# A change to a kernel

A Trainium2 kernel in raw Bass. Each change is traced through the code before it is run; then its result is given, and at the end why.

## The inputs

From the reference program:

~~~python
kernel_name = 'mk_perceiver_d2_seqx_r4_09e98b'
~~~

The reference program's inputs, by name, type and shape:

~~~text
x: float32 [8, 64, 256]
ctx_1024: float32 [8, 1024, 256]
fside_Bx16xSxS2_0: float32 [8, 16, 64, 1024]
L0_xattn_Wq: float32 [256, 256]
L0_xattn_Wk: float32 [256, 256]
L0_xattn_Wv: float32 [256, 256]
L0_xattn_Wo: float32 [256, 256]
L0_xattn_W1: float32 [1024, 256]
L0_xattn_b1: float32 [1024]
L0_xattn_W2: float32 [256, 1024]
L0_xattn_b2: float32 [256]
L0_xattn_g1: float32 [256]
L0_xattn_be1: float32 [256]
L0_xattn_g2: float32 [256]
L0_xattn_be2: float32 [256]
L0_attn_Ww: float32 [256, 256]
L0_attn_Wr: float32 [256, 256]
L0_attn_decay: float32 [4]
L0_attn_log_alpha: float32 [4]
L0_ffn_Wg: float32 [8, 256, 1024]
L0_ffn_Wu: float32 [8, 256, 1024]
L0_ffn_Wd: float32 [8, 1024, 256]
L1_xattn_Wq: float32 [256, 1024]
L1_xattn_Wkv: float32 [256, 2048]
L1_xattn_Wout: float32 [1024, 256]
L1_xattn_bout: float32 [256]
L1_attn_W_qkv: float32 [768, 256]
L1_attn_W_proj: float32 [256, 256]
L1_attn_b_proj: float32 [256]
L1_attn_ln_gamma: float32 [256]
L1_attn_ln_beta: float32 [256]
L1_attn_spatial_centers: float32 [256, 2]
L1_ffn_Wr: float32 [8, 256]
L1_ffn_br: float32 [8]
L1_ffn_W1: float32 [8, 1024, 256]
L1_ffn_b1: float32 [8, 1024]
L1_ffn_W2: float32 [8, 256, 1024]
L1_ffn_b2: float32 [8, 256]
~~~

## The kernel

This version passes the check below. Parts that the changes do not touch are left out, as marked.

~~~python
import numpy as np
import concourse.bass as bass
from concourse import mybir
from concourse.alu_op_type import AluOpType as ALU
F32 = mybir.dt.float32
F32R = mybir.dt.float32r
ACT = mybir.ActivationFunctionType
AX = mybir.AxisListType
P = 128
B, S, D = 8, 64, 256
TOK = B * S
NT = TOK // P
KC = D // P
KEYS = 1024
KT = KEYS // P
# ... lines 16 to 22 stand in the diff
XH, XD = 16, 64
GRP, GI = 8, 8
GM = KEYS // S
EPS = 1e-5
BIG = 1e30
def const_layout():
    p = np.arange(P)[:, None]
    c = np.arange(P)[None, :]
    c8 = np.arange(8)[None, :]
    i, j = np.arange(S)[None, :], p % S
    parts = {
# ... lines 34 to 36 left out
        "pick64": (p % 64 == np.arange(64)[None, :]),
        "half2": ((p % 32) // DK == np.arange(2)[None, :]),
        "group": np.where(p % GI == c % GI, 0.0, -BIG),
        "upper": i > j,
        "dist": np.where(i > j, i - j, 0),
        "low0": (j % 2 == 1) & (i == j - 1),
# ... lines 43 to 55 stand in the diff
        parts[f"up{k}"] = (i // (2 * s) == j // (2 * s)) & (i // s % 2 == 1) & (j // s % 2 == 0)
    at, where, cols = 0, {}, []
    for name, a in parts.items():
        a = np.asarray(a, np.float32)
        where[name] = (at, at + a.shape[1])
        at += a.shape[1]
# ... lines 62 to 66 left out
TILES = [("T", 4, 0), ("T", 4, 1), ("T", 5, 0), ("T", 5, 1), ("K", 2), ("T", 6, 1), ("T", 6, 0), ("T", 7, 1),
# ... lines 68 to 74 left out
    if tile[0] == "T" and tile[1] >= 4:
        return b - 1
    return b
class Chain:
    def __init__(self, eng, sem):
        self.eng, self.sem, self.base, self.n = eng, sem, 0, 0
    def add(self, ins):
        self.n += 1
        return ins.then_inc(self.sem, 1)
    def sync(self):
        self.eng.wait_ge(self.sem, self.base + self.n)
    def step(self, ins):
        self.add(ins)
        self.sync()
    def enter(self, i, per):
        self.before, self.per = self.base + self.n, per
        self.base, self.n = i * per + self.before, 0
    def leave(self, times):
        assert self.n == self.per, self.n
        self.base, self.n = self.before + times * self.per, 0
def perceiver(nc, A, out):
    sems = {}
    def sem(name):
        if name not in sems:
            sems[name] = nc.alloc_semaphore(name)
        return sems[name]
    def sb(name, *shape):
        return nc.alloc_sbuf_tensor(name, [P, *shape], F32)
# ... lines 103 to 117 stand in the diff
    PS = nc.alloc_psum_tensor("PS", [P, 8, 512], F32)
    def C(name):
        a, b = CONST_AT[name]
        return consts[:, a:b]
    class Carve:
        def __init__(self, at=0):
            self.at = at
        def __call__(self, *shape):
            n = int(np.prod(shape))
            v = arena[:, self.at:self.at + n]
            self.at += n
            assert self.at <= 36000, self.at
            if len(shape) == 1:
                return v
            names = "abcd"[:len(shape)]
            return v.rearrange(f"p ({' '.join(names)}) -> p {' '.join(names)}",
                               **{k: s for k, s in zip(names[1:], shape[1:])})
    def carve_r(carve, name, *shape):
        carve.at += -(arena_base // 4 + carve.at) % 8
        t = nc.alloc_sbuf_tensor_at(name, [P, *shape], F32R, offset=arena_base + 4 * carve.at)
        carve.at += int(np.prod(shape))
        assert carve.at <= 36000, carve.at
        return t
    def wide(ap):
        return ap.bitcast(F32)
    def bank(n, k=1):
        return PS[:, n:n + k, :].rearrange("p a b -> p (a b)")
    def bcast(ap, axis, shape):
        return ap.unsqueeze(axis).to_broadcast([ap.shape[0], *shape])
# ... lines 147 to 159 left out
    ca.at = after_w
# ... lines 161 to 179 left out
    MT, IT, T, TT, X = (cb(MH, NT, S) for _ in range(5))
# ... lines 181 to 195 left out
    after_wo1 = cd.at
    wq1, wkT1 = cd(KC, FF), cd(FC, D)
    hT_flat = hT[:].rearrange("p a b -> p (a b)")
# ... lines 199 to 201 left out
    after_ub = cd.at
    Ub0 = [Ub[:, 0], tmp_tok[:].rearrange("p a b -> p (a b)").rearrange("p (g n) -> p g n", g=GRP)]
    Z, PTx = cd(2, 4, P), cd(2, 4, P)
    qs1 = cd(2, TOK)
    mx1, rs1, ri1 = cd(2, 4), cd(2, 4), cd(2, 4)
# ... lines 207 to 245 stand in the diff
    def ln_dve(dve, ch, k, src, dst, signal=None):
        ch.sync()
        for t in range(NT):
# ... lines 249 to 259 left out
    def ln_act(act, k):
        act.wait_ge(sem("ln_var"), NT * k + 1)
        act.activation(std, mv[:, :, 1], ACT.Sqrt, bias=eps).then_inc(sem("ln_std"), 1)
# ... lines 263 to 270 left out
    def warm(pe, b, n):
        for _ in range(n):
            pe.matmul(PS[:, b, 0:D], C("ident"), consts[:, 0:D], start=True, stop=True)
    def tr_dve(dve, k, dst, b0=0, affine=None):
        dve.wait_ge(sem("tr_ps"), 2 * k - 1)
        if affine:
            dve.tensor_scalar(dst[:, 0], bank(b0), cols[:, 0:1], cols[:, 2:3], ALU.mult,
                              ALU.add).then_inc(sem("tr_sb"), 1)
        else:
            dve.tensor_copy(dst[:, 0], bank(b0)).then_inc(sem("tr_sb"), 1)
    def tr_act(act, k, dst, b0=0, affine=None):
        act.wait_ge(sem("tr_ps"), 2 * k)
        if affine:
            act.activation(dst[:, 1], bank(b0 + 1), ACT.Identity, scale=cols[:, 1:2],
                           bias=cols[:, 3:4]).then_inc(sem("tr_sb"), 1)
        else:
            act.copy(dst[:, 1], bank(b0 + 1)).then_inc(sem("tr_sb"), 1)
    def split_act(act, k, b0=0):
        act.wait_ge(sem("tr_ps"), 2 * k)
        for kc in range(KC):
            act.copy(xnT_h[:, kc], bank(b0 + kc)).then_inc(sem("tr_h"), 1)
    def split_dve(dve, n, b0=0):
        for kc in range(KC):
            dve.wait_ge(sem("tr_h"), 2 * n + kc - 1)
# ... lines 295 to 317 left out
    with nc.Block() as block:
        @block.sync
        def _(sp):
            sp.dma_start(x_tok[:], A["x"].rearrange("(t p) d -> p t d", p=P)).then_inc(sem("in_x"), 16)
            sp.dma_start(consts[:], A["consts"]).then_inc(sem("in_const"), 16)
            def w_in(dst, src, s):
                sp.dma_start(dst, src.rearrange("(k p) n -> p k n", p=P)).then_inc(sem(s), 16)
# ... lines 325 to 327 left out
            def context_in(b, first=False):
                if not first:
                    sp.wait_ge(sem("a_cl"), b * 2)
# ... lines 331 to 333 left out
            def bias_in(b, u, first=False):
                if not first:
                    for g in range(2):
                        sp.wait_ge(sem(f"a_tps{g}"), b * 8 + u - 7)
# ... lines 338 to 353 left out
            sp.wait_ge(sem("a_wkv"), 1)
            w_in(wo0, A["wo0"], "in_wo0")
            sp.wait_ge(sem("a_ot"), 2 * B + 1)
# ... lines 357 to 360 left out
            sp.wait_ge(sem("a2_o"), 2)
            with sp.Fori(0, NEXP // 2) as i:
                for e2 in range(2):
                    sp.wait_ge(sem("c_wl"), i * 16 + 8 * e2 + 8)
# ... lines 365 to 367 left out
            sp.wait_ge(sem("c_dn"), 4 + 8 * NEXP)
# ... lines 369 to 372 left out
            with sp.Fori(0, B // 2) as i:
                for j in range(2):
                    b = i * 2 + j
                    sp.wait_ge(sem("d_sim"), b * 2 + 1)
# ... lines 377 to 379 left out
                    sp.wait_ge(sem("d_w"), b * 4 + 1)
                    settle(sp)
                    sp.dma_start(ctxG[j], A["ctxG"][bass.ds(b, 1)].rearrange("a p g n -> p (a g) n"))\
                      .then_inc(sem(f"d_ctxG{j}"), 16)
            for dc in range(KC):
# ... lines 385 to 390 stand in the diff
            sp.wait_ge(sem("x_tok"), 6)
            sp.dma_start(out.rearrange("(t p) d -> p t d", p=P), x_tok[:]).then_inc(sem("stored"), 16)
            sp.wait_ge(sem("stored"), 16)
        @block.gpsimd
        def _(pool):
            def context(b, i, first=False):
# ... lines 397 to 400 left out
                for ki in range(KC):
                    pool.tensor_copy(ctx_h[i][:, ki], ctxT0[:, ki]).then_inc(sem("a_ch"), 1)
                context_low(b, i)
            def context_low(b, i):
                for ki in range(KC):
                    pool.wait_ge(sem("a_ch"), b * 2 + ki + 1)
# ... lines 407 to 425 left out
            pool.dma_start(cols[:], A["cols"]).then_inc(sem("in_vecs"), 16)
            pool.dma_start(vecs[:], A["vecs"].partition_broadcast(P)).then_inc(sem("in_vecs"), 16)
            def masked(name):
                return bcast(C(name), 1, (NT, S))
            for h in range(MH):
                pool.wait_ge(sem("b_t"), h + 1)
                pool.tensor_tensor(TT[:, h], MT[:, h], masked("up0"), ALU.mult).then_inc(sem("b_pool"), 1)
                pool.wait_ge(sem("b_pool"), 2 * h + 1)
                pool.tensor_tensor(TT[:, h], masked("pick64"), TT[:, h], ALU.subtract).then_inc(sem("b_pool"), 1)
# ... lines 435 to 442 left out
            pool.wait_ge(sem("d_ue0"), 2 * FC)
            def grouped(i, j):
# ... lines 445 to 447 left out
                pool.tensor_copy(Ub0[j].rearrange("p g (h i) -> p g h i", i=GI),
                                 U[:, 0, :, bass.ds(b * S, S)].rearrange("p h (g i) -> p g h i", i=GI))\
                    .then_inc(sem("d_ub0"), 1)
            pool.wait_ge(sem("d_ub0"), 1)
            grouped(0, 1)
            with pool.Fori(1, B // 2) as i:
# ... lines 454 to 460 stand in the diff
                        pool.wait_ge(sem("e_y"), 1)
                    else:
                        pool.wait_ge(sem("e_yown"), 4 * i + n)
                    pool.tensor_tensor(pair(y_tok, i), pair(y_tok, i), vec(v), ALU.mult if n == 0 else ALU.add)\
                        .then_inc(sem("e_yown"), 1)
# ... lines 466 to 478 stand in the diff
            pe.sem_inc(sem("d_w"), 5)
            pe.sem_inc(sem("d_t"), 2)
            pe.sem_inc(sem("c_dn"), 4)
            pe.wait_ge(sem("in_const"), 16)
            tr_pe(pe, 1, xn_tok)
# ... lines 484 to 490 left out
            def tile_free(b, *tile, first=False, last_batch=False, tail=False):
                at, early = TILES.index(tile), False
                while True:
                    at -= 3
                    if at < 0:
                        if early:
                            return
                        at, early = at + len(TILES), True
# ... lines 499 to 546 left out
                n = tile_bank("T", u, g)
# ... lines 548 to 551 left out
            def weighted(b, kc):
                if kc == 0:
                    pe.wait_ge(sem("a_vev"), b * 4 + 4)
                for g in range(2):
                    pe.wait_ge(sem(f"a_tev{g}"), b * 8 + 4 * kc + 4)
                pe.wait_ge(sem("a_ot"), b * 2 + kc + 1)
# ... lines 558 to 643 left out
            halves = [slice(0, S), slice(S, P)]
# ... lines 645 to 707 left out
            def down(i, s, start=False, stop=False):
                pe.wait_ge(sem("c_hl"), i * 16 + s + 1)
                for t in range(NT):
                    tk = slice(t * P, (t + 1) * P)
                    last = mm3(pe, PS[:, 4 + t, 0:D], (h_h[:, s % 4, tk], h_l[:, s % 4, tk]),
                               (w_h[:, s % 4, 4 * P:], w_l[:, s % 4, 4 * P:]), start, stop)
                last.then_inc(sem("c_dn"), 1)
# ... lines 715 to 772 left out
            def sums(i, j):
# ... lines 774 to 780 left out
                for hf in range(2):
                    pe.wait_ge(sem("d_te"), b * 2 + hf + 1)
                    for dc in range(KC):
# ... lines 784 to 788 left out
                        last.then_inc(sem("d_w"), 1)
# ... lines 790 to 801 left out
            for c in range(FC):
# ... lines 803 to 809 left out
                last.then_inc(sem("d_o"), 1)
            pe.wait_ge(sem("d_oe"), FC)
            tok_mm(pe, hT, wo1, 2, sem("d_out"))
# ... lines 813 to 861 left out
            def weighted(t):
                def at(kc):
                    return kc * D + (t % 2) * P
                for kc in range(KC):
                    for j in range(4):
                        pe.matmul(PS[32 * j:32 * j + 32, 2 * (t // 2) + 1, at(kc):at(kc) + P], C("pair32"),
                                  PT[:, t, 2 * j + kc, :], start=True, stop=True)
                for kc in range(KC):
                    for b2 in range(2):
# ... lines 871 to 877 stand in the diff
            turned(1)
            turned(2)
# ... lines 880 to 888 left out
            for t in range(NT):
# ... lines 890 to 894 left out
                if t % 2:
                    last.then_inc(sem("e_out"), 1)
# ... lines 897 to 901 left out
            for t in range(NT):
                for ki in range(KC):
                    last = pe.matmul(PS[:, 2, t * NEXP:(t + 1) * NEXP], xnT[:, ki, t * P:(t + 1) * P],
# ... lines 905 to 911 stand in the diff
            pe.matmul(counts(0, NT), C("earlier"), chose(0, NT), start=False, stop=False)
            for back in range(1, NT + 1):
                last = pe.matmul(counts(back, NT + 1), C("ones"), chose(0, NT + 1 - back), start=False,
                                 stop=back == NT)
# ... lines 916 to 978 stand in the diff
            ln_act(act, 1)
            def context(ki):
                act.wait_ge(sem("a_ctx_in"), 16)
                act.copy(ctx_h[0][:, ki], ctxT0[:, ki]).then_inc(sem("a_ch"), 1)
            tr_act(act, 1, xnT)
            act.wait_ge(sem("in_wkv0"), 32)
            act.copy(wk_h[:], wk0).then_inc(sem("a_wkvh"), 1)
            act.copy(wv_h[:], wv0).then_inc(sem("a_wkvh"), 1)
            context(0)
            context(1)
            for mo in range(KC):
                act.wait_ge(sem("a_qps"), mo + 1)
                act.mul(qT0[:, mo], bank(2 + mo), DK ** -0.5).then_inc(sem("a_qsb"), 1)
            for mo in range(KC):
                act.wait_ge(sem("a_qsb"), mo + 1)
                act.copy(q_h[:, mo], qT0[:, mo]).then_inc(sem("a_qh"), 1)
# ... lines 995 to 1010 left out
                act.copy(pT[:, u % 4, 4:8, :].rearrange("p a b -> p (a b)"), bank(tile_bank("T", u, 1)))\
# ... lines 1012 to 1084 left out
            for k in range(1, LEVELS):
                for h in range(MH):
                    act.wait_ge(sem("b_x"), 4 * (k - 1) + h + 1)
                    act.copy(X[:, h].rearrange("p a b -> p (a b)"), PS[:, h, 0:NT * S]).then_inc(sem("b_xsb"), 1)
            for i in range(2):
                act.wait_ge(sem("b_vn"), i + 1)
                act.copy(two(vnew, i), bank(4 + i)).then_inc(sem("b_vnsb"), 1)
            tr_act(act, 5, aT)
            ln_act(act, 5)
            def weights(i, s):
# ... lines 1095 to 1097 left out
                act.copy(w_h[:, s % 4, :], stage[s // 8 % 2][:, s % 8, :]).then_inc(sem("c_wh"), 1)
            def experts(i, last_two=False):
                for s in range(16):
# ... lines 1101 to 1106 left out
                    act.copy(h_h[:, s % 4, :], hm[:, s % 2, :]).then_inc(sem("c_hh"), 1)
# ... lines 1108 to 1122 left out
            for c in range(FC):
                if c + 1 < FC:
                    queries(c + 1)
                for h2 in range(2):
                    act.wait_ge(sem("d_u1"), 2 * c + h2 + 1)
                    act.copy(U[:, 1, 2 * c + h2, :], bank(3 + 2 * h2)).then_inc(sem("d_ue1"), 1)
            act.wait_ge(sem("d_ue0"), 2 * FC)
# ... lines 1130 to 1138 left out
            def transposed(b):
                for hf in range(2):
                    act.wait_ge(sem("d_t"), b * 2 + hf + 3)
                    act.copy(PTx[:, hf].rearrange("p a b -> p (a b)"), bank(2 + hf)).then_inc(sem("d_te"), 1)
            def summed(b):
                for hf in range(2):
                    act.wait_ge(sem("d_w"), b * 4 + hf * 2 + 7)
# ... lines 1146 to 1155 left out
            for c in range(FC):
                act.wait_ge(sem("d_o"), c + 1)
                act.copy(hT[:, c, :], bank(c % 2)).then_inc(sem("d_oe"), 1)
# ... lines 1159 to 1163 left out
            act.mul(qTe[:, 0], bank(4), DK ** -0.5).then_inc(sem("e_qsb"), 1)
            act.wait_ge(sem("e_qk"), 3)
            act.mul(qTe[:, 1], bank(6), DK ** -0.5).then_inc(sem("e_qsb"), 1)
            act.wait_ge(sem("e_qk"), 4)
# ... lines 1168 to 1177 stand in the diff
                z = Ze[:, t].rearrange("p a b -> p (a b)")
                act.activation(z, z, ACT.Exp).then_inc(sem("e_e"), 1)
            def turned(t):
# ... lines 1181 to 1189 left out
            exps(3)
            turned(2)
            act.wait_ge(sem("e_t"), 7)
# ... lines 1193 to 1231 stand in the diff
            dve.sem_inc(sem("a_ot"), 1)
            dve.sem_inc(sem("d_z"), 2)
            dve.sem_inc(sem("d_we0"), 2)
# ... lines 1235 to 1240 left out
            ln_dve(dve, ch, 1, x_tok, xn_tok, sem("tr_src"))
            tr_dve(dve, 1, xnT)
            def key(b, n):
                c = slice((n % 2) * 512, (n % 2 + 1) * 512)
                dve.wait_ge(sem("a_kh"), b * 4 + n + 1)
                dve.tensor_tensor(kT_l[:, n // 2, c], bank(tile_bank("K", n)), wide(kT_h[:, n // 2, c]),
                                  ALU.subtract).then_inc(sem("a_kl"), 1)
# ... lines 1248 to 1252 left out
            def inverse(b, kc):
                dve.wait_ge(sem("a_exp"), b * 8 + 4 * kc + 4)
                ch.step(dve.reciprocal(rinv0, rsum0[:, 4 * kc:4 * kc + 4]))
                dve.tensor_tensor(rdiag, bcast(rinv0, 2, (4, 32)), bcast(C("pair32"), 1, (4, 32)),
                                  ALU.mult).then_inc(sem("a_rl"), 1)
            def outputs(b, kc):
                dve.wait_ge(sem("a_pv"), b * 2 + kc + 1)
# ... lines 1260 to 1280 left out
                dve.tensor_copy(pT[:, u % 4, 0:4, :].rearrange("p a b -> p (a b)"), bank(tile_bank("T", u, 0)))\
# ... lines 1282 to 1391 left out
            blocks = lambda b: PS[:, b, 0:NT * S].rearrange("p (t c) -> p t c", t=NT)
# ... lines 1393 to 1450 left out
            ln_dve(dve, ch, 6, x_tok, xn_tok, sem("tr_src"))
# ... lines 1452 to 1477 left out
            def summed(b):
                for hf in range(2):
                    dve.wait_ge(sem("d_w"), b * 4 + hf * 2 + 6)
# ... lines 1481 to 1484 left out
            dve.wait_ge(sem("d_ue1"), 2 * FC)
# ... lines 1486 to 1502 left out
            for i in range(2):
                dve.wait_ge(sem("d_out"), i + 1)
# ... lines 1505 to 1508 left out
            ln_dve(dve, ch, 7, x_tok, xn_tok, sem("tr_src"))
            tr_dve(dve, 8, xnT)
            ln_stats(dve, ch, xn_tok, range(NT))
            ln_dve(dve, ch, 8, xn_tok, y_tok).then_inc(sem("e_y"), 1)
# ... lines 1513 to 1522 stand in the diff
                    .rearrange("p j (c k) -> p j c k", k=S)
                m4 = mxe[:, t].rearrange("p (j c) -> p j c", j=4)
                dve.wait_ge(sem("e_s"), 2 * (t // 2) + 2)
                ch.step(dve.reduce_max(m4, s4, axis=AX.X))
                dve.tensor_tensor(Ze[:, t].rearrange("p (j c) k -> p j c k", j=4), s4, bcast(m4, 3, (4, 4, S)),
                                  ALU.subtract).then_inc(sem("e_z"), 1)
            def output(n):
# ... lines 1530 to 1533 left out
                dve.tensor_tensor(aT[:, :, tk], num, rie[:, :, tk], ALU.mult).then_inc(sem("e_a"), 1)
# ... lines 1535 to 1541 left out
            for i in range(2):
                dve.wait_ge(sem("e_out"), i + 1)
# ... lines 1544 to 1547 left out
            ln_dve(dve, ch, 9, x_tok, xn_tok, sem("tr_src"))
            tr_dve(dve, 9, xnT)
            dve.wait_ge(sem("f_log"), 1)
            router_b = bcast(vecs[:, V_RBR, 0:NEXP], 1, (NT, NEXP))
            ch.step(dve.tensor_tensor(logit, PS[:, 2, 0:NT * NEXP].rearrange("p (t e) -> p t e", t=NT), router_b,
                                      ALU.add))
            ch.step(dve.reduce_max(top, logit, axis=AX.X))
# ... lines 1555 to 1619 stand in the diff
            ch.sync()
            dve.sem_inc(sem("x_tok"), 1)
def kernel(**inputs):
# ... lines 1623 to 1656 left out
    A, sent = {}, {}
    for k, v in arrays.items():
        v = np.ascontiguousarray(v)
        sent[f"in_{k}"] = v
        A[k] = nc.dram_tensor(f"in_{k}", v.shape, mybir.dt.from_np(v.dtype), kind="ExternalInput").ap()
# ... lines 1662 to 1665 left out
~~~

## The check

Each version is built for the chip and then run in the instruction-level simulator with its race detector on. The run must end, and the outputs must be finite and agree with the reference within bounds. A version can fail by a data race, a semaphore race, a deadlock, NaN or inf, wrong values, a read of memory that it has not written, or a refusal by the build. The simulator fills memory that was never written with NaN and refuses most reads of bytes that still belong to an earlier tile.

## Change 1, to the kernel above

~~~diff
--- before.py
+++ after.py
@@ -16,7 +16,9 @@
 H, DK = 16, 16
 FF, FC = 1024, 8
 NEXP = 8
-NB = NT + NEXP - 1
+BLK = 64
+OVER = TOK // BLK - 1
+PAIRS = NEXP // 2 + (OVER + 1) // 2
 ROW1 = KC * FF + FC * D + FC
 MH, MD = 4, 64
 LEVELS = 6
@@ -43,13 +45,14 @@
         "first": np.broadcast_to(8.0 - c8, (P, 8)),
         "ones": np.ones((P, P)),
         "earlier": (p < c),
-        "column": np.broadcast_to(c, (P, P)),
+        "column": np.broadcast_to(np.arange(2 * P), (P, 2 * P)),
         "row": p,
-        "full": np.broadcast_to(P * np.arange(NT), (P, NT)),
-        "before": np.broadcast_to((P * (c8.T > c8)).reshape(1, -1), (P, NEXP * NEXP)),
-        "upto": np.broadcast_to((P * (c8.T >= c8)).reshape(1, -1), (P, NEXP * NEXP)),
-        "block": np.broadcast_to(P * np.arange(NB), (P, NB)),
-        "slot": p + P * np.arange(NB),
+        "base": np.broadcast_to(BLK * c8, (P, NEXP)),
+        "full": np.broadcast_to(BLK * np.arange(1, OVER + 1), (P, OVER)),
+        "before": np.broadcast_to((BLK * (c8.T > c8)).reshape(1, -1), (P, NEXP * NEXP)),
+        "upto": np.broadcast_to((BLK * (c8.T >= c8)).reshape(1, -1), (P, NEXP * NEXP)),
+        "block": np.broadcast_to(BLK * np.arange(OVER), (P, OVER)),
+        "slot": np.where(np.arange(PAIRS) < PAIRS - 1, p + P * np.arange(PAIRS), p % BLK + P * np.arange(PAIRS)),
     }
     for k in range(LEVELS):
         s = 2 ** k
@@ -103,15 +106,20 @@
     consts = sb("consts", CONST.shape[1])
     x_tok = sb("x_tok", NT, D)
     xn_tok = sb("xn_tok", NT, D)
+    y_tok_at = nc.sbuf_base
     y_tok = sb("y_tok", NT, D)
+    tmp_tok_at = nc.sbuf_base
     tmp_tok = sb("tmp_tok", NT, D)
     xnT = sb("xnT", KC, TOK)
+    aT_at = nc.sbuf_base
     aT = sb("aT", KC, TOK)
     vecs = sb("vecs", NVEC, D)
     cols = sb("cols", 12 + 2 * MH)
     small = sb("small", 256)
     hT = sb("hT", FC, TOK)
+    xnT_h_at = nc.sbuf_base
     xnT_h = nc.alloc_sbuf_tensor("xnT_h", [P, KC, TOK], F32R)
+    xnT_l_at = nc.sbuf_base
     xnT_l = nc.alloc_sbuf_tensor("xnT_l", [P, KC, TOK], F32R)
     arena_base = nc.sbuf_base
     arena = sb("arena", 36000)
@@ -207,39 +215,47 @@
     ce = Carve()
     qTe = ce(KC, TOK)
     kz = ce(KC, 2, TOK)
-    Ze = ce(NT, H, S)
     PT = ce(NT, H // 2, P)
-    mxe, rie = ce(NT, H), ce(KC, TOK)
-    assert ce.at <= after_wo1
+    mxe = ce(NT, H)
+    Ze = hT_flat.rearrange("p (t h k) -> p t h k", t=NT, h=H)
+    rie = tmp_tok[:].rearrange("p a b -> p (a b)").rearrange("p (k n) -> p k n", k=KC)
+    after_e = ce.at
     ce = Carve(after_wo1)
     wqkv, wproj = ce(KC, 3 * D), ce(KC, D)
-    ce.at = after_wo1 + 2 * KC * FF
-    vpair = ce(B, H // 2, 2, DK)
-    assert ce.at <= after_ub
-    cf = Carve()
-    wblk = cf(3, ROW1)
-    wf1 = [wblk[:, j, 0:KC * FF].rearrange("p (k n) -> p k n", k=KC) for j in range(3)]
-    wf2 = [wblk[:, j, KC * FF:KC * FF + FC * D].rearrange("p (k n) -> p k n", k=FC) for j in range(3)]
-    bf1 = [wblk[:, j, KC * FF + FC * D:] for j in range(3)]
+    vpair = [nc.alloc_sbuf_tensor_at(f"vpair{n}", [P, B // 2, H // 2, 2, DK], F32, offset=at)
+             for n, at in enumerate((xnT_h_at, xnT_l_at))]
+    assert after_e + 3 * ROW1 <= after_wo1 and 36000 - 3 * ROW1 >= ce.at
+    homes = [36000 - (3 - n) * ROW1 for n in range(3)] + [after_e + n * ROW1 for n in range(3)]
+    homes += [0, 36000 - 4 * ROW1]
+    assert after_e + 3 * ROW1 <= homes[7]
+    wblk = [arena[:, at:at + ROW1] for at in homes]
+    wf1 = [w[:, 0:KC * FF].rearrange("p (k n) -> p k n", k=KC) for w in wblk]
+    wf2 = [w[:, KC * FF:KC * FF + FC * D].rearrange("p (k n) -> p k n", k=FC) for w in wblk]
+    bf1 = [w[:, KC * FF + FC * D:] for w in wblk]
+    cf = Carve(ROW1)
     wrt, b2f = cf(KC, NEXP), cf(D)
     logit, eq8, oh8 = cf(NT, NEXP), cf(NT, NEXP), cf(NT, NEXP)
     top = cf(NT)
-    ohT8 = cf(TOK)
-    over, blocks8 = cf(NEXP, NT), cf(NEXP)
+    over, blocks8 = cf(NEXP, OVER), cf(NEXP)
     ends3, ends, starts3, starts = cf(NEXP, NEXP), cf(NEXP), cf(NEXP, NEXP), cf(NEXP)
-    ended, owner, owner_row = cf(NB, NEXP), cf(NB), cf(NB)
-    place3, place = cf(NT, NEXP), cf(NT)
-    rel_place = cf(NB, NT)
+    ended, owner, owner_row = cf(OVER, NEXP), cf(OVER), cf(OVER)
+    rank3, rank, beyond = cf(NT, NEXP), cf(NT), cf(NT)
+    base3, base, start3, start = cf(NT, NEXP), cf(NT), cf(NT, NEXP), cf(NT)
+    first_place, place, rel_place = cf(NT), cf(NT), cf(3, NT)
     placed = cf(NT, P)
-    placeT = cf(TOK)
-    xg = cf(KC, P)
-    hb = cf(FC, P)
-    xn_h, xn_l = carve_r(cf, "xn_h", NT, D), carve_r(cf, "xn_l", NT, D)
-    pick = carve_r(cf, "pick", 3, NT, P)
-    pickT = carve_r(cf, "pickT", 3, TOK)
     yb_h, yb_l = carve_r(cf, "yb_h", D), carve_r(cf, "yb_l", D)
-    rows = nc.alloc_sbuf_tensor_at("rows", [P, NB], mybir.dt.int32, offset=arena_base + 4 * cf.at)
-    cf(NB)
+    rows = nc.alloc_sbuf_tensor_at("rows", [P, OVER], mybir.dt.int32, offset=arena_base + 4 * cf.at)
+    cf(OVER)
+    assert cf.at <= after_e
+    hb = hT_flat[:, 0:FC * P].rearrange("p (c n) -> p c n", c=FC)
+    xg = hT_flat[:, FC * P:FC * P + KC * 2 * P].rearrange("p (k n) -> p k n", k=KC)
+    ohT8, placeT = hT_flat[:, 2048:2048 + TOK], hT_flat[:, 2560:2560 + TOK]
+    def by_tile(ap):
+        return ap.rearrange("p a b -> p (a b)").rearrange("p (t d) -> p t d", t=NT)
+    xn_h, xn_l = by_tile(xnT_h[:]), by_tile(xnT_l[:])
+    pick = [nc.alloc_sbuf_tensor_at(f"pick{g}", [P, NT, 2 * P], F32R, offset=at)
+            for g, at in enumerate((y_tok_at, tmp_tok_at))]
+    pickT = nc.alloc_sbuf_tensor_at("pickT", [P, 2, TOK], F32R, offset=aT_at)
     def ln_stats(dve, ch, src, tiles):
         for t in tiles:
             ch.add(dve.bn_stats(stats[:, t, :], src[:, t, :]))
@@ -385,6 +401,19 @@
                 sp.wait_ge(sem(f"d_u{dc}"), 2 * FC)
             w_in(wqkv, A["wqkv"], "in_wqkv")
             w_in(wproj, A["wproj"], "in_wqkv")
+            def expert_in(e):
+                sp.dma_start(wblk[e], A["wf"][e * P:(e + 1) * P]).then_inc(sem(f"f_w{e // 2}"), 16)
+            sp.wait_ge(sem("d_w"), 4 * B + 5)
+            for e in (0, 1, 2):
+                expert_in(e)
+            sp.wait_ge(sem("d_o"), FC)
+            for e in (3, 4):
+                expert_in(e)
+            sp.wait_ge(sem("d_out"), 2)
+            expert_in(5)
+            sp.wait_ge(sem("e_out"), 2)
+            for e in (6, 7):
+                expert_in(e)
             sp.wait_ge(sem("x_tok"), 5)
             w_in(wrt, A["wrt"], "in_wrt")
             sp.dma_start(b2f[0:NEXP], A["b2f"]).then_inc(sem("in_wrt"), 16)
@@ -454,7 +483,8 @@
                 grouped(i, 0)
                 grouped(i, 1)
             pool.wait_ge(sem("d_w"), 4 * B + 5)
-            pool.memset(vpair, 0.0).then_inc(sem("e_set"), 1)
+            for n in range(2):
+                pool.memset(vpair[n][:], 0.0).then_inc(sem("e_set"), 1)
             for i in range(2):
                 for n, v in enumerate((V_LNG, V_LNB, V_BPROJ)):
                     if n == 0:
@@ -466,13 +496,12 @@
                 pool.wait_ge(sem("e_yown"), 4 * i + 3)
                 pool.tensor_tensor(pair(x_tok, i), pair(x_tok, i), pair(y_tok, i), ALU.add)\
                     .then_inc(sem("e_yown"), 1)
-            pool.wait_ge(sem("f_rows"), 1)
-            for k in range(NB):
-                if k >= 3:
-                    pool.wait_ge(sem("f_dn"), k - 2)
-                pool.indirect_dma_start(wblk[:, k % 3, :], None, A["wf"],
-                                        bass.IndirectOffsetOnAxis(ap=rows[:, k:k + 1], axis=0))\
-                    .then_inc(sem(f"f_w{k % 3}"), 16)
+            pool.wait_ge(sem("f_routed"), 4)
+            for o in range(OVER):
+                pool.wait_ge(sem("f_dn"), o // 2 + 1)
+                pool.indirect_dma_start(wblk[o], None, A["wf"],
+                                        bass.IndirectOffsetOnAxis(ap=rows[:, o:o + 1], axis=0))\
+                    .then_inc(sem(f"f_o{o // 2}"), 16)
         @block.tensor
         def _(pe):
             pe.sem_inc(sem("d_sim"), 3)
@@ -871,7 +900,7 @@
                         b = 2 * t + b2
                         for j in range(4):
                             last = pe.matmul(PS[32 * j:32 * j + 32, 2 * (t // 2), at(kc) + b2 * S:at(kc) + (b2 + 1) * S],
-                                             vpair[:, b, 4 * kc + j].rearrange("p h d -> p (h d)"),
+                                             vpair[b // 4][:, b % 4, 4 * kc + j, :, :].rearrange("p h d -> p (h d)"),
                                              PT[:, t, 2 * j + kc, b2 * S:(b2 + 1) * S], start=True, stop=True)
                 last.then_inc(sem("e_o"), 1)
             turned(0)
@@ -905,7 +934,7 @@
                                      wrt[:, ki, :], start=ki == 0, stop=ki == KC - 1)
             last.then_inc(sem("f_log"), 1)
             warm(pe, 7, 4)
-            pe.wait_ge(sem("f_oh8"), 1)
+            pe.wait_ge(sem("f_routed"), 1)
             counts = lambda a, b: PS[:, 4, a * NEXP:b * NEXP]
             chose = lambda a, b: oh8[:, a:b, :].rearrange("p t e -> p (t e)")
             pe.matmul(counts(0, NT + 1), zero8, C("column")[:, 0:(NT + 1) * NEXP], start=True, stop=False)
@@ -916,63 +945,72 @@
             last.then_inc(sem("f_count"), 1)
             for t in range(NT):
                 last = pe.transpose(PS[0:NEXP, 3, t * P:(t + 1) * P], oh8[:, t, :], C("ident"))
-            last.then_inc(sem("f_oht"), 1)
-            warm(pe, 7, 10)
-            def gather(k, j):
-                pe.wait_ge(sem("f_pick"), k + 1)
+            last.then_inc(sem("f_count"), 1)
+            warm(pe, 7, 5)
+            def gather(g):
+                pe.wait_ge(sem("f_pick"), g + 1)
                 for kc in range(KC):
                     for t in range(NT):
                         for part in (xn_h, xn_l):
-                            last = pe.matmul(PS[:, 0, kc * P:(kc + 1) * P], part[:, t, kc * P:(kc + 1) * P],
-                                             pick[:, j, t, :], start=t == 0 and part is xn_h,
+                            last = pe.matmul(PS[:, 0, kc * 2 * P:(kc + 1) * 2 * P], part[:, t, kc * P:(kc + 1) * P],
+                                             pick[g % 2][:, t, :], start=t == 0 and part is xn_h,
                                              stop=t == NT - 1 and part is xn_l)
                 last.then_inc(sem("f_x"), 1)
-            def scatter(k, j, last_block=False):
-                pe.wait_ge(sem("f_yl"), k + 1)
-                pe.wait_ge(sem("f_pickT"), k + 1)
+            def scatter(p, last_pair=False):
+                pe.wait_ge(sem("f_yl"), p + 1)
+                pe.wait_ge(sem("f_pickT"), p + 1)
                 for t in range(NT):
                     for part in (yb_h, yb_l):
                         last = pe.matmul(PS[:, 6 + t // 2, (t % 2) * D:(t % 2 + 1) * D],
-                                         pickT[:, j, t * P:(t + 1) * P], part[:], start=False,
-                                         stop=last_block and t % 2 == 1 and part is yb_l)
+                                         pickT[:, p % 2, t * P:(t + 1) * P], part[:], start=False,
+                                         stop=last_pair and t % 2 == 1 and part is yb_l)
                 return last
-            def step(i, j, first=False, last_step=False):
-                k = i * 3 + j
-                pe.wait_ge(sem(f"f_w{j}"), i * 16 + 16)
-                pe.wait_ge(sem("f_xg"), k + 1)
+            def up(p, blocks):
+                pe.wait_ge(sem(f"f_w{p}" if p < 4 else f"f_o{p - 4}"), 16 * len(blocks))
+                pe.wait_ge(sem("f_xg"), p // 2 + 1)
                 for c in range(FC):
-                    for ki in range(KC):
-                        last = pe.matmul(PS[:, 1 + c // 4, (c % 4) * P:(c % 4 + 1) * P],
-                                         wf1[j][:, ki, c * P:(c + 1) * P], xg[:, ki, :],
-                                         start=ki == 0, stop=ki == KC - 1)
+                    for n, e in enumerate(blocks):
+                        tok = slice((p % 2) * P + n * BLK, (p % 2) * P + (n + 1) * BLK)
+                        at = n * 4 * BLK + (c % 4) * BLK
+                        for ki in range(KC):
+                            for r in halves:
+                                last = pe.matmul(PS[r, 1 + c // 4, at:at + BLK],
+                                                 wf1[e][:, ki, c * P + r.start:c * P + r.stop], xg[:, ki, tok],
+                                                 start=ki == 0, stop=ki == KC - 1)
                     if c % 4 == 3:
                         last.then_inc(sem("f_upd" if c // 4 else "f_upa"), 1)
-                if not first:
-                    scatter(k - 1, (j + 2) % 3)
-                if not last_step:
-                    gather(k + 1, (j + 1) % 3)
-                for c in range(FC):
-                    pe.wait_ge(sem("f_hd" if c // 4 else "f_ha"), k * 4 + c % 4 + 1)
-                    last = pe.matmul(PS[:, 5, 0:D], hb[:, c, :], wf2[j][:, c, :], start=c == 0, stop=c == FC - 1)
+            def down(p, blocks):
+                if len(blocks) == 2:
+                    for c in range(FC):
+                        pe.wait_ge(sem("f_hd" if c // 4 else "f_ha"), 8 * p + 2 * (c % 4) + 2)
+                        for n, e in enumerate(blocks):
+                            last = pe.matmul(PS[halves[n], 5, 0:D], hb[:, c, n * BLK:(n + 1) * BLK], wf2[e][:, c, :],
+                                             start=c == 0, stop=c == FC - 1)
+                else:
+                    for c in range(FC):
+                        pe.wait_ge(sem("f_hd" if c // 4 else "f_ha"), 8 * p + c % 4 + 1)
+                        last = pe.matmul(PS[halves[c % 2], 5, 0:D], hb[:, c, 0:BLK], wf2[blocks[0]][:, c, :],
+                                         start=c < 2, stop=c >= FC - 2)
                 last.then_inc(sem("f_dn"), 1)
-            pe.wait_ge(sem("f_xnl"), 1)
-            gather(0, 0)
-            pe.wait_ge(sem("f_placed"), 1)
-            pe.matmul(bank(4), C("ones"), placed.rearrange("p a b -> p (a b)"), start=True, stop=True)\
-              .then_inc(sem("f_place"), 1)
-            pe.wait_ge(sem("f_ohs"), 1)
+            pe.wait_ge(sem("f_routed"), 2)
+            gather(0)
+            pe.wait_ge(sem("f_turned"), 1)
             for t in range(NT):
                 pe.matmul(PS[:, 6 + t // 2, (t % 2) * D:(t % 2 + 1) * D], ohT8[0:NEXP, t * P:(t + 1) * P],
                           b2f[0:NEXP], start=t % 2 == 0, stop=False)
-            step(0, 0, first=True)
-            step(0, 1)
-            step(0, 2)
-            with pe.Fori(1, NB // 3) as i:
-                for j in range(3):
-                    step(i, j)
-            step(NB // 3, 0)
-            step(NB // 3, 1, last_step=True)
-            scatter(NB - 1, 1, last_block=True).then_inc(sem("f_done"), 1)
+            for p in range(PAIRS):
+                blocks = [e for e in (p % 4 * 2, p % 4 * 2 + 1) if p < 4 or e < OVER]
+                up(p, blocks)
+                if p == 0:
+                    pe.wait_ge(sem("f_routed"), 3)
+                    pe.matmul(bank(4), C("ones"), placed.rearrange("p a b -> p (a b)"), start=True, stop=True)\
+                      .then_inc(sem("f_place"), 1)
+                else:
+                    scatter(p - 1)
+                if p % 2 and p < PAIRS - 1:
+                    gather(p // 2 + 1)
+                down(p, blocks)
+            scatter(PAIRS - 1, last_pair=True).then_inc(sem("f_done"), 1)
         @block.scalar
         def _(act):
             act.sem_inc(sem("d_we1"), 2)
@@ -1168,10 +1206,10 @@
             for h2 in range(2):
                 last = act.activation(kz[:, 1, h2, :], bank(7), ACT.Copy, scale=half2[:, h2:h2 + 1])
             last.then_inc(sem("e_ksb"), 1)
-            act.wait_ge(sem("e_set"), 1)
+            act.wait_ge(sem("e_set"), 2)
             for n in range(2):
                 act.wait_ge(sem("e_v"), n + 1)
-                act.copy(vpair[0:S, 4 * n:4 * n + 4, :, 0, :],
+                act.copy(vpair[n][0:S, :, :, 0, :],
                          PS[0:S, n, :].rearrange("p (b g d) -> p b g d", b=4, d=DK)).then_inc(sem("e_vsb"), 1)
             def exps(t):
                 act.wait_ge(sem("e_z"), t + 1)
@@ -1193,39 +1231,29 @@
             act.copy(PT[:, 3, 0:4, :].rearrange("p a b -> p (a b)"), bank(6)).then_inc(sem("e_te3"), 1)
             ln_act(act, 9)
             tr_act(act, 9, xnT)
-            act.copy(xn_h[:].rearrange("p a b -> p (a b)"), xn_tok[:].rearrange("p a b -> p (a b)"))\
-               .then_inc(sem("f_xnh"), 1)
-            act.wait_ge(sem("f_oht"), 1)
-            act.copy(ohT8[0:NEXP], PS[0:NEXP, 3, :]).then_inc(sem("f_ohs"), 1)
-            def tokens(k):
-                act.wait_ge(sem("f_x"), k + 1)
-                act.copy(xg.rearrange("p a b -> p (a b)"), PS[:, 0, 0:KC * P]).then_inc(sem("f_xg"), 1)
-            def result(k):
-                act.wait_ge(sem("f_dn"), k + 1)
+            act.copy(xn_h, xn_tok[:]).then_inc(sem("f_xnh"), 1)
+            act.wait_ge(sem("f_count"), 2)
+            act.copy(ohT8[0:NEXP], PS[0:NEXP, 3, :]).then_inc(sem("f_turned"), 1)
+            def tokens(g):
+                act.wait_ge(sem("f_x"), g + 1)
+                act.copy(xg.rearrange("p a b -> p (a b)"), bank(0)).then_inc(sem("f_xg"), 1)
+            tokens(0)
+            for p in range(PAIRS):
+                blocks = [e for e in (p % 4 * 2, p % 4 * 2 + 1) if p < 4 or e < OVER]
+                act.wait_ge(sem(f"f_w{p}" if p < 4 else f"f_o{p - 4}"), 16 * len(blocks))
+                act.wait_ge(sem("f_upa"), p + 1)
+                for c in range(4):
+                    for n, e in enumerate(blocks):
+                        at = n * 4 * BLK + c * BLK
+                        act.activation(hb[:, c, n * BLK:(n + 1) * BLK], PS[:, 1, at:at + BLK], ACT.Relu,
+                                       bias=bf1[e][:, c:c + 1]).then_inc(sem("f_ha"), 1)
+                if p == 0:
+                    act.wait_ge(sem("f_place"), 1)
+                    act.copy(placeT, bank(4)).then_inc(sem("f_turned"), 1)
+                if p % 2 and p < PAIRS - 1:
+                    tokens(p // 2 + 1)
+                act.wait_ge(sem("f_dn"), p + 1)
                 act.copy(yb_h[:], PS[:, 5, 0:D]).then_inc(sem("f_yh"), 1)
-            def step(i, j, first=False, last_step=False):
-                k = i * 3 + j
-                if not first:
-                    result(k - 1)
-                act.wait_ge(sem(f"f_w{j}"), i * 16 + 16)
-                act.wait_ge(sem("f_upa"), k + 1)
-                for c in range(4):
-                    act.activation(hb[:, c, :], PS[:, 1, c * P:(c + 1) * P], ACT.Relu, bias=bf1[j][:, c:c + 1])\
-                       .then_inc(sem("f_ha"), 1)
-                if not last_step:
-                    tokens(k + 1)
-            tokens(0)
-            act.wait_ge(sem("f_place"), 1)
-            act.copy(placeT, bank(4)).then_inc(sem("f_placeT"), 1)
-            step(0, 0, first=True)
-            step(0, 1)
-            step(0, 2)
-            with act.Fori(1, NB // 3) as i:
-                for j in range(3):
-                    step(i, j)
-            step(NB // 3, 0)
-            step(NB // 3, 1, last_step=True)
-            result(NB - 1)
         @block.vector
         def _(dve):
             ch = Chain(dve, sem("dve_own"))
@@ -1513,10 +1541,10 @@
             dve.wait_ge(sem("e_qk"), 2)
             dve.tensor_tensor(kz[:, 0], bcast(bank(5), 1, (2, TOK)), bcast(C("half2"), 2, (2, TOK)),
                               ALU.mult).then_inc(sem("e_ksb"), 1)
-            dve.wait_ge(sem("e_set"), 1)
+            dve.wait_ge(sem("e_set"), 2)
             for n in range(2):
                 dve.wait_ge(sem("e_v"), n + 1)
-                dve.tensor_copy(vpair[S:P, 4 * n:4 * n + 4, :, 1, :],
+                dve.tensor_copy(vpair[n][S:P, :, :, 1, :],
                                 PS[S:P, n, :].rearrange("p (b g d) -> p b g d", b=4, d=DK)).then_inc(sem("e_vsb"), 1)
             def scores(t):
                 s4 = PS[:, 4 * (1 - t // 2):4 * (1 - t // 2) + 4, (t % 2) * D:(t % 2 + 1) * D]\
@@ -1555,65 +1583,65 @@
             ch.step(dve.tensor_tensor(eq8, logit, bcast(top, 2, (NT, NEXP)), ALU.is_equal))
             ch.step(dve.tensor_tensor(eq8, eq8, bcast(C("first"), 1, (NT, NEXP)), ALU.mult))
             ch.step(dve.reduce_max(top, eq8, axis=AX.X))
-            dve.tensor_tensor(oh8, eq8, bcast(top, 2, (NT, NEXP)), ALU.is_equal).then_inc(sem("f_oh8"), 1)
+            dve.tensor_tensor(oh8, eq8, bcast(top, 2, (NT, NEXP)), ALU.is_equal).then_inc(sem("f_routed"), 1)
+            dve.wait_ge(sem("f_routed"), 1)
+            ch.step(dve.tensor_tensor(base3, oh8, bcast(C("base"), 1, (NT, NEXP)), ALU.mult))
+            ch.step(dve.reduce_sum(base, base3, axis=AX.X))
             dve.wait_ge(sem("f_xnh"), 1)
-            dve.tensor_tensor(xn_l[:], xn_tok[:], wide(xn_h[:]), ALU.subtract).then_inc(sem("f_xnl"), 1)
+            dve.tensor_tensor(xn_l, xn_tok[:], wide(xn_h), ALU.subtract).then_inc(sem("f_routed"), 1)
             dve.wait_ge(sem("f_count"), 1)
-            ch.step(dve.tensor_tensor(over, bcast(PS[:, 4, NT * NEXP:(NT + 1) * NEXP], 2, (NEXP, NT)),
-                                      bcast(C("full"), 1, (NEXP, NT)), ALU.is_gt))
+            ch.step(dve.tensor_tensor(rank3, PS[:, 4, 0:NT * NEXP].rearrange("p (t e) -> p t e", t=NT), oh8, ALU.mult))
+            ch.step(dve.reduce_sum(rank, rank3, axis=AX.X))
+            ch.step(dve.tensor_scalar(beyond, rank, float(BLK), None, ALU.is_ge))
+            ch.step(dve.tensor_tensor(first_place, rank, base, ALU.add))
+            ch.step(dve.scalar_tensor_tensor(rel_place[:, 0], beyond, 4096.0, first_place, ALU.mult, ALU.add))
+            def picks(g, at):
+                dve.tensor_tensor(pick[g % 2][:], bcast(C("column"), 1, (NT, 2 * P)), bcast(at, 2, (NT, 2 * P)),
+                                  ALU.is_equal).then_inc(sem("f_pick"), 1)
+            picks(0, rel_place[:, 0])
+            ch.step(dve.tensor_scalar_add(rel_place[:, 1], rel_place[:, 0], -2.0 * P))
+            picks(1, rel_place[:, 1])
+            ch.step(dve.tensor_tensor(over, bcast(PS[:, 4, NT * NEXP:(NT + 1) * NEXP], 2, (NEXP, OVER)),
+                                      bcast(C("full"), 1, (NEXP, OVER)), ALU.is_gt))
             ch.step(dve.reduce_sum(blocks8, over, axis=AX.X))
             square = lambda ap: ap.rearrange("p (a b) -> p a b", a=NEXP)
             ch.add(dve.tensor_tensor(ends3, bcast(blocks8, 1, (NEXP, NEXP)), square(C("upto")), ALU.mult))
             ch.step(dve.tensor_tensor(starts3, bcast(blocks8, 1, (NEXP, NEXP)), square(C("before")), ALU.mult))
             ch.add(dve.reduce_sum(ends, ends3, axis=AX.X))
             ch.step(dve.reduce_sum(starts, starts3, axis=AX.X))
-            ch.step(dve.tensor_tensor(ended, bcast(ends, 1, (NB, NEXP)), bcast(C("block"), 2, (NB, NEXP)), ALU.is_le))
+            ch.step(dve.tensor_tensor(start3, oh8, bcast(starts, 1, (NT, NEXP)), ALU.mult))
+            ch.step(dve.reduce_sum(start, start3, axis=AX.X))
+            ch.step(dve.scalar_tensor_tensor(start, start, float(BLK * NEXP - BLK), base, ALU.add, ALU.subtract))
+            ch.step(dve.tensor_tensor(start, start, beyond, ALU.mult))
+            ch.step(dve.tensor_tensor(place, first_place, start, ALU.add))
+            dve.tensor_tensor(placed, bcast(C("ident"), 1, (NT, P)), bcast(place, 2, (NT, P)), ALU.mult)\
+               .then_inc(sem("f_routed"), 1)
+            ch.step(dve.tensor_tensor(ended, bcast(ends, 1, (OVER, NEXP)), bcast(C("block"), 2, (OVER, NEXP)),
+                                      ALU.is_le))
             ch.step(dve.reduce_sum(owner, ended, axis=AX.X))
             ch.step(dve.tensor_scalar(owner, owner, float(NEXP - 1), float(P), ALU.min, ALU.mult))
             ch.step(dve.tensor_scalar(owner_row, owner, C("row")[:, 0:1], None, ALU.add))
-            dve.tensor_copy(rows[:], owner_row).then_inc(sem("f_rows"), 1)
-            ch.step(dve.tensor_tensor(place3, PS[:, 4, 0:NT * NEXP].rearrange("p (t e) -> p t e", t=NT),
-                                      bcast(starts, 1, (NT, NEXP)), ALU.add))
-            ch.step(dve.tensor_tensor(place3, place3, oh8, ALU.mult))
-            ch.step(dve.reduce_sum(place, place3, axis=AX.X))
-            ch.step(dve.tensor_tensor(rel_place, bcast(place, 1, (NB, NT)), bcast(C("block"), 2, (NB, NT)),
-                                      ALU.subtract))
-            def picks(k, j):
-                dve.tensor_tensor(pick[:, j], bcast(C("column"), 1, (NT, P)),
-                                  bcast(rel_place[:, bass.ds(k, 1), :].rearrange("p a t -> p (a t)"), 2, (NT, P)),
-                                  ALU.is_equal).then_inc(sem("f_pick"), 1)
-            def picksT(k, j):
-                dve.tensor_tensor(pickT[:, j, :], placeT, C("slot")[:, bass.ds(k, 1)].to_broadcast([P, TOK]),
+            dve.tensor_copy(rows[:], owner_row).then_inc(sem("f_routed"), 1)
+            ch.add(dve.tensor_scalar_add(rel_place[:, 1], place, -float(BLK * NEXP)))
+            ch.step(dve.tensor_scalar_add(rel_place[:, 2], place, -float(BLK * NEXP) - 2.0 * P))
+            for p in range(PAIRS):
+                blocks = [e for e in (p % 4 * 2, p % 4 * 2 + 1) if p < 4 or e < OVER]
+                dve.wait_ge(sem(f"f_w{p}" if p < 4 else f"f_o{p - 4}"), 16 * len(blocks))
+                dve.wait_ge(sem("f_upd"), p + 1)
+                for c in range(4, FC):
+                    for n, e in enumerate(blocks):
+                        at = n * 4 * BLK + (c - 4) * BLK
+                        dve.tensor_scalar(hb[:, c, n * BLK:(n + 1) * BLK], PS[:, 2, at:at + BLK],
+                                          bf1[e][:, c:c + 1], 0.0, ALU.add, ALU.max).then_inc(sem("f_hd"), 1)
+                if p == 0:
+                    dve.wait_ge(sem("f_turned"), 2)
+                dve.tensor_tensor(pickT[:, p % 2, :], placeT, C("slot")[:, p:p + 1].to_broadcast([P, TOK]),
                                   ALU.is_equal).then_inc(sem("f_pickT"), 1)
-            def result(k):
-                dve.wait_ge(sem("f_yh"), k + 1)
+                if p in (1, 3):
+                    dve.wait_ge(sem("f_x"), p // 2 + 1)
+                    picks(2 + p // 2, rel_place[:, 1 + p // 2])
+                dve.wait_ge(sem("f_yh"), p + 1)
                 dve.tensor_tensor(yb_l[:], PS[:, 5, 0:D], wide(yb_h[:]), ALU.subtract).then_inc(sem("f_yl"), 1)
-            def step(i, j, first=False, last_steps=False):
-                k = i * 3 + j
-                if not first:
-                    result(k - 1)
-                dve.wait_ge(sem(f"f_w{j}"), i * 16 + 16)
-                dve.wait_ge(sem("f_upd"), k + 1)
-                for c in range(4):
-                    dve.tensor_scalar(hb[:, 4 + c, :], PS[:, 2, c * P:(c + 1) * P], bf1[j][:, 4 + c:5 + c], 0.0,
-                                      ALU.add, ALU.max).then_inc(sem("f_hd"), 1)
-                if not last_steps:
-                    picks(k + 2, (j + 2) % 3)
-                picksT(k, j)
-            picks(0, 0)
-            dve.tensor_tensor(placed, bcast(C("ident"), 1, (NT, P)), bcast(place, 2, (NT, P)), ALU.mult)\
-               .then_inc(sem("f_placed"), 1)
-            picks(1, 1)
-            dve.wait_ge(sem("f_placeT"), 1)
-            step(0, 0, first=True)
-            step(0, 1)
-            step(0, 2)
-            with dve.Fori(1, NB // 3) as i:
-                for j in range(3):
-                    step(i, j)
-            step(NB // 3, 0, last_steps=True)
-            step(NB // 3, 1, last_steps=True)
-            result(NB - 1)
             dve.wait_ge(sem("f_done"), 1)
             for i in range(2):
                 ch.add(dve.tensor_tensor(two(x_tok, i), bank(6 + i), two(x_tok, i), ALU.add))
~~~

### Trace

1. Hunks in order.
- Constants: `NB` goes. `BLK`=64, `OVER`=7 and `PAIRS`=4+4=8 arrive; `column` widens to 256, `base` is new, and `full`, `before`, `upto`, `block`, `slot` change.
- Bases: five `nc.sbuf_base` values are recorded.
- Carving: `Ze` moves to `hT`, `rie` to `tmp_tok`, `vpair` to `xnT_h`/`xnT_l`. Eight `wblk` homes appear; `xn_h`/`xn_l`, `pick` and `pickT` overlay old tensors.
- SP: `expert_in`, `f_w0..3`.
- Pool: two memsets, waits `f_routed` 4 and `f_dn`, increments `f_o0..3`.
- PE: `vpair` index, `f_routed`, `f_count`, banks 0, 1, 2, 4, 5, 6, 7, 8 pairs.
- ACT: `e_set` 2, `f_turned`, static loop.
- DVE: `e_set` 2, routing arithmetic, picks, static loop.

2. Space. `ROW1`=2048+2048+8=4104. `after_e`=1024+2048+4096+64=7232. Homes: 23688, 27792, 31896, 7232, 11336, 15440, 0, 19584. Home 5 ends at 19544, at or below 19584. Home 6 ends at 4104, where `cf` starts. `cf` takes 272+96+4+64+144+70 = 650, then 40+72+20 = 782, then 512 and 512 plus at most 7 of padding, then 7: about 1820, ending near 5924 against 7232. Both asserts on `after_wo1` need it within 19544..21640; its value is in left-out lines. `consts` grows by about half a KiB.

3. Do the overlays fit? `vpair[n]` is 4*8*2*16=1024 words, as is `xnT_h`. `pick[g]` is 4*256=1024, as `y_tok`; `pickT` is 2*512, as `aT`; `Ze` is 4*16*64=4096, exactly `hT`. In `hT`, `hb` is 0..1023, `xg` 1024..1535, `ohT8` 2048..2559 and `placeT` 2560..3071, all disjoint. The tensors directly before each recorded base have sizes that are multiples of 4096 bytes, so rounding an allocation start would not separate a recorded base from its tensor.

4. When do the expert loads land? Homes 0..2 wait on `d_w` 4B+5: the initial 5 plus four per batch, so the last weighted context product. Homes 3, 4 wait on `d_o` 8, home 5 on `d_out` 2 (after `wo1` is read), homes 6, 7 on `e_out` 2, after every reader of `qTe`, `kz`, `PT`, `wqkv`, `wproj`. Which stage-d buffers lie at 23688 and above, and whether anything there is read after the last `d_w`, rests on left-out lines; the old memset of an area below `after_ub` used the same wait. `wrt` and `b2f` lie in the `PT` area, and their load follows the `e_out` wait on SP.

5. Do two DMAs on one `f_w` semaphore allow an early pass? `expert_in` gives 16 each; e=2 and e=3 share `f_w1`. Consumers wait for `16 * len(blocks)`=32, the whole total, so no partial mix meets it. The Trainium skill's DMA page warns of shared semaphores where a wait can pass on another transfer's share. `f_o3` gets one DMA (o=6) and its waits ask 16.

6. `vpair`: the memsets give `e_set` 1 and 2, and ACT and DVE wait for 2. Slice `vpair[n][0:S, :, :, 0, :]` is 64x4x8x16, matching `PS[0:S, n, :]` as b=4, g=8, d=16. PE reads `vpair[b // 4][:, b % 4, ...]`, 32 columns. `xn_h` is written after `tr_act(act, 9, xnT)`, whose `tr_ps` wait follows those PE reads in order.

7. Routing arithmetic. `over` counts thresholds 64..448 exceeded: ceil(n/64)-1. The sum is at most 7 with 512 tokens. For rank below 64, `place`=rank+64e. Beyond, `start`+448-base is added: rank+starts+448, which is 512+starts+(rank-64). Example: expert 2, rank 70, starts 0: first_place 198, add 448-128=320, place 518. `rel_place[:, 0]` gets +4096, so that token is in no first-round pick. `owner` counts ends at or below 64*o; clamped to 7 and times 128 it addresses `wf` rows.

8. `f_routed`: `oh8` 1, `xn_l` 2, `placed` 3, `rows` 4, all DVE and each issued in that order. PE waits 1, 2, 3; pool 4. DVE itself waits for 1 before `base3` reads `oh8`. `f_count` 1 is the counts, 2 the transposes; ACT waits 2, DVE 1. `f_turned` 1 is `ohT8`, 2 `placeT`; PE waits 1, DVE 2. Is bank 4 overwritten while DVE reads it? PE's `placed` product waits `f_routed` 3, after both reads of bank 4.

9. Picks. `picks(0)`, `picks(1)` give `f_pick` 2. `rel_place[:, 1]` is rewritten from `place` much later on the same DVE FIFO, after many `ch.step` waits, so the earlier read is over. At p=1 DVE waits `f_x` 1 and refills `pick[0]` with place-512; at p=3 it waits `f_x` 2 and refills `pick[1]` with place-768. PE runs `gather(1)` at p=1, `gather(2)` at p=3 (`f_pick` 3), `gather(3)` at p=5 (`f_pick` 4). Counts match.

10. Trip p=0. PE: `up` after `f_w0` 32 and `f_xg` 1, then bank 4 and `f_place`, then `down` waiting `f_ha` and `f_hd` up to 8. ACT gives eight `f_ha`, then waits `f_place`. DVE gives eight `f_hd`, waits `f_turned` 2, gives `f_pickT`, waits `f_yh` 1. No cycle: none of PE's `down(0)` needs depends on `f_dn`.

11. Middle trip p=3: blocks 6, 7. PE `up` (`f_xg` 2, columns 128..255), `scatter(2)` (`f_yl` 3, `f_pickT` 3), `gather(2)`, `down` (`f_ha` up to 32). ACT gives ha to 32, then `tokens(2)` waits `f_x` 3; `up(3)` precedes that gather on PE, so `xg` is free. `hb` reuse: ACT waited `f_dn` 3, DVE `f_yh` 3 behind it. `pickT` slot 1: `scatter(1)` ran before `up(3)`, and DVE waited `f_upd` 4.

12. Last trip p=7: blocks `[6]`, `f_o3` 16. Earlier trips gave 56, so waits are 56+1..56+4; ACT and DVE give four each. `down` puts even c in partitions 0..63 and odd c in 64..127, `start=c < 2`. `slot` for column 7 is `p % BLK`+896, and block 6 begins at 512+384=896, so both halves scatter onto the same tokens and sum.

13. PSUM groups. In `up`, the two `halves` groups are open together in one bank at different quadrants; the skill's PSUM page says `first_mm` clears only the bank times the quadrants written, so neither loses its bits. Columns reach 256+192+64=512. `down` uses the same split in bank 5. Bank 5 is rewritten only after `f_yl` of the previous pair; banks 1 and 2 only after all of that pair's `f_ha` and `f_hd`; bank 0 after `f_xg`.

14. Pool: o=0,1 wait `f_dn` 1 (pair 0 used wblk 0, 1); o=6 waits `f_dn` 4 (pair 3 used wblk 6). `down` waited for both hidden halves, so the bias reads are over too.

15. `pick[0]` lies on `y_tok`, which pool last reads in its `x_tok` addition. The DVE residual wait covering this sits in left-out lines, but DVE adds to the same `x_tok` that pool adds to, in printed order before LN 9. `tmp_tok` is last `rie`, touched by DVE before its later `ch.step` waits; `aT` is read by PE before `e_out`, and DVE waits `e_out` 2.

16. Forecast: every printed count, slot and bank closes. The riskiest new access is the early write of `wblk[0..2]` over stage-d memory, closed by `sp.wait_ge(sem("d_w"), 4 * B + 5)` as far as the print shows. A pass is expected, with a race over left-out buffers the chief residual risk.

Verdict before the run: it passes the check (chance of passing: 77 in 100).

### Result

The version passed the check. It also gave the right result on a Trainium2 chip.

## Why change 1 passed

A near version failed with a data race:

~~~text
RaceCondition: Single-core race (core 0)
READ(arena) without proper synchronization with prior op WRITE(arena) which is DVE instruction #1072, but this READ is only synchronized with DVE instructions through #1071.
Prior Instruction I-7559 : DVE TensorTensor wait:S[dve_own]>=186 out=[dt.float32@arena_set+4440:[[36000, 128], [1, 32]]] in=[dt.float32@arena_set+4408:[[36000, 128], [1, 32]], dt.float32@arena_set+4472:[[36000, 128], [1, 4], [0, 8]]] op=AluOpType.is_equal  update:S[f_oh8]++1
[cut]
~~~

From that version to this one (the hunks that bear on the fault; 12 others are left out):

~~~diff
--- before.py
+++ after.py
@@ -1584,9 +1584,10 @@
             ch.step(dve.tensor_tensor(eq8, eq8, bcast(C("first"), 1, (NT, NEXP)), ALU.mult))
             ch.step(dve.reduce_max(top, eq8, axis=AX.X))
-            dve.tensor_tensor(oh8, eq8, bcast(top, 2, (NT, NEXP)), ALU.is_equal).then_inc(sem("f_oh8"), 1)
+            dve.tensor_tensor(oh8, eq8, bcast(top, 2, (NT, NEXP)), ALU.is_equal).then_inc(sem("f_routed"), 1)
+            dve.wait_ge(sem("f_routed"), 1)
             ch.step(dve.tensor_tensor(base3, oh8, bcast(C("base"), 1, (NT, NEXP)), ALU.mult))
             ch.step(dve.reduce_sum(base, base3, axis=AX.X))
             dve.wait_ge(sem("f_xnh"), 1)
-            dve.tensor_tensor(xn_l, xn_tok[:], wide(xn_h), ALU.subtract).then_inc(sem("f_xnl"), 1)
+            dve.tensor_tensor(xn_l, xn_tok[:], wide(xn_h), ALU.subtract).then_inc(sem("f_routed"), 1)
             dve.wait_ge(sem("f_count"), 1)
             ch.step(dve.tensor_tensor(rank3, PS[:, 4, 0:NT * NEXP].rearrange("p (t e) -> p t e", t=NT), oh8, ALU.mult))
~~~

The place most likely to break is the new read of `oh8` on the engine that has just written it: `base3` multiplies `oh8` immediately after the `is_equal` that produces it. That producer increments the routing semaphore and is outside the `Chain`, so no `ch.step` before `base3` covers it. `dve.wait_ge(sem("f_routed"), 1)`, placed between the two, closes it.

The near version shows what the line prevents. Its message names the unsynchronised write as DVE #1072, the `is_equal` with `out` at arena offset 4440 and update `f_oh8`. Offset 4440 is `oh8`: 4104 + 272 + 32 + 32. The reader is known only through #1071. The message does not print the reader; it is likely `base3`, the next instruction.

The starting kernel had no such wait and needed none. There DVE first read `oh8` after `dve.wait_ge(sem("f_count"), 1)`, and PE raised `f_count` only after waiting `f_oh8`. The new `base3` comes before that wait.

The rule comes from the message and from the Trainium skill's VectorE page: issue order and DRAIN do not make a same-engine read after write safe. The near version on a chip is not run.

The regrouped semaphores hold too: `f_routed` counts four DVE increments in a fixed order, and each `f_w`/`f_o` wait asks for the full total.

The trace in hindsight. The forecast was right. Step 8 decided it, with "DVE itself waits for 1 before `base3` reads `oh8`", though it was passed in one sentence and the last step called another access the riskiest. No step is found false. Recounted: `after_e` 7232, the eight homes, the `cf` end near 5924, place 518, 56 earlier hidden increments, slot 896. Step 2 (`after_wo1`), step 4 (stage-d buffers at 23688 and above) and step 15 (last accesses of `y_tok`, `tmp_tok` and `aT`) rested on left-out lines. The clean build and simulator run settle the asserts and show no race there; the correct chip output agrees but proves no ordering.

To carry over. When an instruction is inserted that reads a result earlier than any reader before it, check that its own engine first passes a wait that covers the producer, such as one on the semaphore the producer raises, or an explicit drain. A producer outside the engine's chain is not covered by the chain's waits on instructions issued before it.
